# A change to a kernel

A Trainium2 kernel in raw Bass. Each change is traced through the code before it is run; then its result is given, and at the end why.

## The inputs

From the reference program:

~~~python
kernel_name = 'mk_flamingo_gated_d2_seqx_r8_71bb53'
~~~

The reference program's inputs, by name, type and shape:

~~~text
x: float32 [16, 64, 512]
ctx_1024: float32 [16, 64, 128]
_lenS2: int32 [16]
mask_SxS2_ff0: float32 [64, 64]
g_xattn: float32 [2]
g_ffn: float32 [2]
L0_xattn_L_sy: float32 [64, 64]
L0_xattn_L_gy_w: float32 [64, 128]
L0_xattn_L_gy_b: float32 [64]
L0_xattn_L_yy_w: float32 [512, 64]
L0_xattn_L_yy_b: float32 [512]
L0_xattn_L_ys: float32 [256, 512]
L0_xattn_L_ss: float32 [256, 64]
L0_xattn_L_gs_w: float32 [256, 128]
L0_xattn_L_gs_b: float32 [256]
L0_xattn_Wa_s: float32 [64, 64]
L0_xattn_Wa_h: float32 [64, 128]
L0_xattn_ba: float32 [64]
L0_xattn_conv_w: float32 [10, 1, 101]
L0_xattn_Wa_f: float32 [64, 10]
L0_xattn_va: float32 [64]
L0_ffn_gate_w: float32 [16, 512]
L0_ffn_bias: float32 [16]
L0_ffn_Wg: float32 [16, 256, 512]
L0_ffn_Wu: float32 [16, 256, 512]
L0_ffn_Wd: float32 [16, 512, 256]
L0_ffn_Sg: float32 [256, 512]
L0_ffn_Su: float32 [256, 512]
L0_ffn_Sd: float32 [512, 256]
L1_ffn_gate_w: float32 [16, 512]
L1_ffn_w_gate_up: float32 [16, 256, 512]
L1_ffn_w_down: float32 [16, 512, 128]
L1_ffn_shared_w_gate_up: float32 [1024, 512]
L1_ffn_shared_w_down: float32 [512, 512]
~~~

## The kernel

This version passes the check below. Parts that the changes do not touch are left out, as marked.

~~~python
from contextlib import ExitStack
import numpy as np
import concourse.bass as bass
from concourse import mybir
ALU = mybir.AluOpType
ACT = mybir.ActivationFunctionType
AX = mybir.AxisListType
F32 = mybir.dt.float32
F16 = mybir.dt.float16
BF16 = mybir.dt.bfloat16
I32 = mybir.dt.int32
U32 = mybir.dt.uint32
P = 128
B, L, H = 16, 64, 512
T, D, HS = 64, 128, 64
A, FCH, KW = 64, 10, 101
NTOK = B * L
NT = NTOK // P
HC = H // P
PAD = 13
KWP = KW + 2 * PAD
NU = T // 2
UA = 12
CHUNKS = [(0, 6), (6, 12), (12, 22), (22, 32)]
E = 16
G, R, HD = 8, 4, 16
EPS = 1e-5
PSCALE = 1024.0
class Moe:
    def __init__(self, tag, inter, top, shared):
        self.tag, self.I, self.K, self.shared = tag, inter, top, shared
        self.IC = inter // P
        self.NB = NTOK * top // P + E - 1
        assert self.NB % 4 == 3
class Turn:
    def __init__(self, j, c):
        self.j, self.c = j, c
        self.par, self.slot = c % 2, c % 4
        self.n = 4 * j + c
        self.h = 2 * j + c // 2
        self.q = j + c // 4
    def next(self, d=1):
        return Turn(self.j, self.c + d)
MOES = [Moe("f0", 256, 4, 1), Moe("f1", 128, 2, 2)]
NEG = -1e30
def constants():
    p = np.arange(P)
    cols = {
        "ident": np.eye(P),
        "dmask": (p[:, None] // B == np.arange(8)[None, :]),
        "bsel": (p[:, None] % B == np.arange(B)[None, :]),
        "bdmask": (p[:, None] // T == np.arange(B)[None, :] // 8),
        "tcount": np.broadcast_to(np.arange(T)[None, :], (P, T)),
        "half": np.full((P, 2 * NT), -0.5),
        "ones": np.ones((P, P)),
# ... lines 56 to 69 left out
def build(nc, a, out, stage):
    _, where = constants()
    with ExitStack() as ctx:
        def sb(name, shape, dt=F32):
            return ctx.enter_context(nc.sbuf_tensor(name, shape, dt))
        def ps(name, shape=(P, 512)):
            return ctx.enter_context(nc.psum_tensor(name, list(shape), F32))
        def sem(name):
            return ctx.enter_context(nc.semaphore(name))
        bank = [ps(f"bank{i}") for i in range(8)]
        const = sb("const", [P, sum(n for _, n in where.values())])
        def cn(name, rows=P):
            at, n = where[name]
            return const[0:rows, at:at + n]
        ident = cn("ident")
# ... lines 85 to 98 left out
        lss = sb("lss", [HS, 4 * HS])
        lgs = sb("lgs", [D, 4 * HS])
        gsb = sb("gsb", [HS, 4])
        wasT = sb("wasT", [HS, 2, A])
# ... lines 103 to 115 left out
        toepA = toep_w[:, 0:2048].bitcast(BF16)
        toepB = toep_w[:, 2048:4096].bitcast(BF16)
        ctx3 = sb("ctx3", [P, 3, 8 * D], BF16)
        ctxr = sb("ctxr", [P, 8 * D])
        comb_d = nc.dram_tensor("comb_d", [P + T, A], F32).ap()
        enc = sb("enc", [P, NU * B])
        pre = region[0:HS, 8192:12288].rearrange("p (l g b) -> p l g b", l=L, g=4)
        ghist = sb("ghist", [D, L, B])
        shist = sb("shist", [HS, L + 1, B])
        prebuf = sb("prebuf", [HS, 4, B])
        s2 = sb("s2", [HS, B])
        c2 = sb("c2", [HS, B])
        al2 = sb("al2", [P, 2, B], F16)
        alr = sb("alr", [P, B])
        alr2 = sb("alr2", [P, B])
        encloc = sb("encloc", [P, NU * B])
        pact = sb("pact", [P, NU * B])
        th = sb("th", [P, NU * B])
# ... lines 134 to 136 left out
        rinv = sb("rinv", [B, 1])
        pn = sb("pn", [P, 2 * T])
        ae = sb("ae", [P, 2, B], F16)
        gT = sb("gT", [D, B])
        tg = sb("tg", [HS, 4, B])
        la = sb("la", [HS, B])
        lb = sb("lb", [HS, B])
# ... lines 144 to 156 left out
        NYG = 8
        yrow = [hidT[:, i // 2, (i % 2) * H:(i % 2 + 1) * H] for i in range(NYG)]
        NBM = MOES[0].NB
        KM = MOES[0].K
# ... lines 161 to 195 left out
        hd = [nc.dram_tensor(f"hid_d{m}", [NTOK, H], F32).ap() for m in range(2)]
        yd = [nc.dram_tensor(f"y_d{m}", [mo.NB * P, H], F32).ap() for m, mo in enumerate(MOES)]
# ... lines 198 to 205 left out
        aT = [x[:, :].rearrange("p (c t) -> p c t", c=4) for x in (enc, th)]
        arec = [sb(f"arec{i}", [P, P]) for i in range(2)]
        attT = region[:, 8192:12288].rearrange("p (r t) -> p r t", r=R)
        def loc(u0, u1):
            return bank[0][:, u0 * B:u1 * B] if u0 < UA else bank[7][:, (u0 - UA) * B:(u1 - UA) * B]
        SW, EB, AT, GT, RG = bank[1], bank[3], bank[4], bank[5], bank[6]
        names = """x_in w_in dchain achain  rstd_rdy hid_rdy tr_rdy tr_used pre_mm pre_used toep_mm comb_rdy comb_st toep_in toep_hi toep_rest ctx_hi ctx_rest
        enc_mm enc_used w_ready init_rdy loc_rdy sw_rdy pact_rdy th_rdy al_rdy eb_rdy nmax_rdy p_rdy r_rdy at_rdy ae_rdy
        alT_rdy gt_rdy gT_rdy rg_rdy tg_rdy c2_rdy tc_rdy s_rdy prebuf_rdy ghist_rdy shist_rdy pb_free
        yg_mm yg_rdy y_mm x1_rdy out_done stat_rdy
        qkv_rdy as_mm  smx_rdy am_rdy aexp_rdy at_mm aT_rdy ao_mm ao_used attb_mm att_x""".split()
# ... lines 217 to 222 left out
        WLOADS = [(const[:, :], a["const"]), (ctxT[:, :, :], a["ctxT"]), (ctxP[:, :, :], a["ctxP"]), (lens_i[:, :], a["lens"]),
# ... lines 224 to 230 left out
        NW = len(WLOADS) + 3
        @block.sync
        def _(sp):
            for i in range(NT):
                sp.dma_start(xres[:, i, :], a["x"][i * P:(i + 1) * P, :]).then_inc(s["x_in"], 16)
            for dst, src in WLOADS:
                sp.dma_start(dst, src).then_inc(s["w_in"], 16)
            sp.wait_ge(s["init_rdy"], 1)
            sp.dma_start(convp[:, PAD:PAD + KW], a["convw"]).then_inc(s["w_in"], 16)
            sp.dma_start(va2[0:A, 1:2], a["va"]).then_inc(s["w_in"], 16)
# ... lines 241 to 247 left out
            def mixture(m):
# ... lines 249 to 257 left out
                for i in range(NT):
                    sp.wait_ge(s["hid_rdy"], (2 * m + 1) * NT + i + 1)
                    sp.dma_start(hd[m][i * P:(i + 1) * P, :], hid[:, i, :]).then_inc(q("hid_st"), 16)
                sp.wait_ge(q("eb_rdy"), 1)
                sp.wait_ge(q("sh_o"), NT * mo.shared)
                def weights(b):
                    sp.wait_ge(q("o_mm"), b.n + 1)
                    e = sp.value_load(ebi[0:1, bass.ds(b.n, 1)], min_val=0, max_val=E - 1)
                    sp.dma_start(wbuf1[b.slot][:, :, 0:2 * mo.I], a[f"w1_{m}"][bass.ds(e, 1)].rearrange("x p c n -> (x p) c n")).then_inc(q(f"w_in{b.slot}"), 16)
                    sp.dma_start(wbuf2[b.slot][:, 0:mo.IC, :], a[f"w2_{m}"][bass.ds(e, 1)].rearrange("x p c n -> (x p) c n")).then_inc(q(f"w_in{b.slot}"), 16)
                def store(b):
                    sp.wait_ge(q("ob_rdy"), b.n + 2)
                    sp.dma_start(yd[m][bass.ds(b.n * P, P), :], ob[b.par][:, :]).then_inc(q(f"ob_st{b.par}"), 16)
                def step(b, more=True):
                    if more:
                        weights(b.next(3))
                    store(b)
# ... lines 275 to 289 left out
        def _(v):
            ch = [0]
            def link(ins):
                ch[0] += 1
                ins.then_inc(s["dchain"], 1)
                v.wait_ge(s["dchain"], ch[0])
# ... lines 296 to 300 left out
            v.memset(pn[:, :], 0.0)
            link(v.memset(yg[HS:HS + 1, :], 1.0))
            v.memset(prebuf[:, 0, 0:1], 0.0).then_inc(s["init_rdy"], 1)
            v.memset(alr[:, :], 0.0).then_inc(s["alT_rdy"], 1)
            v.memset(alr2[:, :], 0.0).then_inc(s["s_rdy"], 1)
            def layernorm_stats():
                for i in range(NT):
                    ins = v.bn_stats(stats[:, i, :], xres[:, i, :])
                link(ins)
                for i in range(NT):
                    ins = v.bn_aggr(mv[:, i, :], stats[:, i, :])
                link(ins)
                v.tensor_scalar(vareps[:, :], mv[:, :, 1], EPS, None, ALU.add).then_inc(s["stat_rdy"], 1)
            def layernorm_apply(n):
                v.wait_ge(s["rstd_rdy"], n)
                if n >= 3:
                    v.wait_ge(s["f0_hid_st"], 16 * NT)
                for i in range(NT):
                    src, dst = xres[:, i, :], hid[:, i, :]
                    if n == 3:
                        src = src.rearrange("p (g r d) -> p g r d", g=G, r=R)
                        dst = dst.rearrange("p (r g d) -> p g r d", g=G, r=R)
                    v.tensor_scalar(dst, src, mv[:, i, 0:1], rstd[:, i:i + 1], ALU.subtract,
                                    ALU.mult).then_inc(s["hid_rdy"], 1)
            def transposed(n):
                for i in range(NT):
                    v.wait_ge(s["tr_rdy"], (n - 1) * NT + i + 1)
                    src = bank[i % 2][:, :].rearrange("p (c t) -> p c t", c=HC)
                    if n == 3:
                        dst = hidT[:, :, :].rearrange("p c t -> p (c t)").rearrange(
                            "p (b c l) -> p c l b", b=B, c=HC)[:, :, i * 8:(i + 1) * 8, :]
                        for c in range(HC):
                            ins = v.tensor_copy(dst[:, c], src[:, c].rearrange("p (l b) -> p l b", b=B))
                        ins.then_inc(s["tr_used"], 1)
                    else:
                        v.tensor_copy(hidT[:, :, i * P:(i + 1) * P], src).then_inc(s["tr_used"], 1)
# ... lines 337 to 347 left out
            link(v.memset(nmax[:, :], 0.0))
            v.tensor_scalar(maskb[:, :], cn("tcount", B), lens_f[:, 0:1], NEG, ALU.is_ge, ALU.mult).then_inc(s["w_ready"], 1)
            for n in range(8):
                g, hf = n // 2, n % 2
                v.wait_ge(s["pre_mm"], n + 1)
                v.tensor_scalar(pre[:, hf * 32:(hf + 1) * 32, g, :],
                                bank[n % 2][0:HS, :].rearrange("p (l b) -> p l b", b=B), gsb[:, g:g + 1],
                                2.0 if g == 2 else 1.0, ALU.add, ALU.mult).then_inc(s["pre_used"], 1)
            v.wait_ge(s["enc_mm"], 1)
            v.tensor_scalar(enc[:, :], bank[2][:, :], bacol[:, 0:1], None, ALU.add).then_inc(s["enc_used"], 1)
            v.wait_ge(s["toep_mm"], 1)
            v.tensor_scalar(comb[0:KWP, :], bank[3][0:KWP, 0:A], 1.0 / PSCALE, None, ALU.mult).then_inc(s["comb_rdy"], 1)
            cflat = ctxP[:, :, :].rearrange("p j d -> p (j d)")
            v.tensor_scalar(cflat, cflat, 1.0 / PSCALE, None, ALU.mult).then_inc(s["ctx_rest"], 1)
            v.wait_ge(s["ctx_hi"], 1)
            v.tensor_tensor(ctxr[:, :], cflat, ctx3[:, 0, :], ALU.subtract).then_inc(s["ctx_rest"], 1)
            v.wait_ge(s["ctx_hi"], 2)
            v.tensor_tensor(ctx3[:, 2, :], ctxr[:, :], ctx3[:, 1, :], ALU.subtract).then_inc(s["ctx_rest"], 1)
            v.wait_ge(s["toep_hi"], 1)
            v.tensor_tensor(tr_f[T:P, :], tr_f[T:P, :], toepA[T:P, :], ALU.subtract).then_inc(s["toep_rest"], 1)
            v.wait_ge(s["toep_hi"], 2)
            v.tensor_tensor(toepB[T:P, :], tr_f[T:P, :], toepA[T:P, :], ALU.subtract).then_inc(s["toep_rest"], 1)
            v.wait_ge(s["loc_rdy"], 1)
            link(v.tensor_tensor(encloc[:, 0:UA * B], enc[:, 0:UA * B], loc(0, UA), ALU.add))
            base = ch[0]
            PER = 5
            with v.Fori(0, L) as l:
                k = [0]
                def clink(ins):
                    k[0] += 1
                    ins.then_inc(s["dchain"], 1)
                    v.wait_ge(s["dchain"], base + l * PER + k[0])
                v.wait_ge(s["sw_rdy"], l + 1)
                for n, (u0, u1) in enumerate(CHUNKS):
                    if u0 == UA:
                        v.wait_ge(s["loc_rdy"], 2 * l + 2)
                        clink(v.tensor_tensor(encloc[:, UA * B:], enc[:, UA * B:], loc(UA, NU), ALU.add))
                    sl = slice(u0 * B, u1 * B)
                    v.tensor_tensor(pact[:, sl].rearrange("p (u b) -> p u b", b=B),
                                    encloc[:, sl].rearrange("p (u b) -> p u b", b=B),
                                    SW[:, 0:B].unsqueeze(1).broadcast_to([P, u1 - u0, B]), ALU.add).then_inc(s["pact_rdy"], 1)
                v.wait_ge(s["eb_rdy"], l + 1)
                v.tensor_reduce(nmax[:, :], EB[0:B, 0:T], AX.X, ALU.max, negate=True).then_inc(s["nmax_rdy"], 1)
                v.wait_ge(s["p_rdy"], l + 1)
                clink(v.reciprocal(rinv[:, :], psum_e[:, :]))
                v.tensor_scalar(pn[0:B, :].rearrange("p (r t) -> p r t", r=2), prob[:, :].unsqueeze(1).broadcast_to([B, 2, T]),
                                rinv[:, 0:1], PSCALE, ALU.mult, ALU.mult).then_inc(s["r_rdy"], 1)
                v.wait_ge(s["at_rdy"], l + 1)
                v.tensor_copy(al2[:, 0, :], AT[:, 0:B]).then_inc(s["al_rdy"], 1)
                v.wait_ge(s["al_rdy"], l + 1)
                clink(v.tensor_tensor(al2[:, 1, :], AT[:, 0:B], al2[:, 0, :], ALU.subtract))
                v.tensor_tensor(ae[:, :, :], al2[:, :, :], cn("bdmask").unsqueeze(1).broadcast_to([P, 2, B]),
                                ALU.mult).then_inc(s["ae_rdy"], 1)
                v.wait_ge(s["gt_rdy"], l + 1)
                v.wait_ge(s["ghist_rdy"], l + 1)
                v.tensor_reduce(gT[:, :], GT[:, 0:2 * B].rearrange("p (s b) -> p b s", s=2), AX.X,
                                ALU.add).then_inc(s["gT_rdy"], 1)
                v.wait_ge(s["loc_rdy"], 2 * l + 3)
                clink(v.tensor_tensor(encloc[:, 0:UA * B], enc[:, 0:UA * B], loc(0, UA), ALU.add))
                v.wait_ge(s["tg_rdy"], l + 1)
                v.scalar_tensor_tensor(la[:, :], tg[:, 0, :], 1.0, tg[:, 2, :], ALU.add, ALU.mult)
                clink(v.scalar_tensor_tensor(lb[:, :], tg[:, 1, :], 1.0, c2[:, :], ALU.add, ALU.mult))
                v.scalar_tensor_tensor(c2[:, :], lb[:, :], 0.5, la[:, :], ALU.mult, ALU.add).then_inc(s["c2_rdy"], 1)
                v.wait_ge(s["tc_rdy"], l + 1)
                v.wait_ge(s["shist_rdy"], l + 1)
                v.scalar_tensor_tensor(s2[:, :], tg[:, 3, :], 1.0, tc[:, :], ALU.add, ALU.mult).then_inc(s["s_rdy"], 1)
                assert k[0] == PER
            ch[0] += L * PER
# ... lines 416 to 422 left out
            def route(m):
                mo = MOES[m]
                K, NB, NK = mo.K, mo.NB, NT * mo.K
# ... lines 426 to 432 left out
                else:
# ... lines 434 to 436 left out
                    v.tensor_tensor(sc2[:, :, :], lg, smax[:, :].unsqueeze(2).broadcast_to([P, NT, E]),
                                    ALU.subtract).then_inc(q("exp_in"), 1)
                    v.wait_ge(q("act_done"), 1)
                    link(v.tensor_reduce(wsum[:, :], sc[:, :, :], AX.X, ALU.add))
# ... lines 441 to 477 left out
                v.tensor_scalar(ebi[:, 0:NB], ebf[:, 0:NB], float(E - 1), None, ALU.min).then_inc(q("eb_rdy"), 1)
# ... lines 479 to 503 left out
            def shared(m):
                mo = MOES[m]
                q = lambda n: s[f"{mo.tag}_{n}"]
                N = NT * mo.shared
                def inner(n):
                    p_ = n % 2
                    hb = bank[p_]
                    v.wait_ge(q("sh_th"), n + 1)
                    link(v.scalar_tensor_tensor(ga[p_][:, :], gth[p_][:, :], 1.0, hb[:, 0:256], ALU.add, ALU.mult))
                    v.tensor_tensor(zb[p_][:, :], ga[p_][:, :], hb[:, 256:512], ALU.mult).then_inc(q("sh_z"), 1)
                def outer(n):
                    p_ = n % 2
                    v.wait_ge(q("sh_zt"), n + 1)
                    v.tensor_copy(zT[p_][:, :, :], bank[2][:, 0:256].rearrange("p (c t) -> p c t", c=2)).then_inc(q("sh_ztr"), 1)
                    v.wait_ge(q("sh_o"), n + 1)
                    i = n % NT
                    if n >= NT:
                        v.wait_ge(q("sh_x"), n - NT + 1)
                    v.scalar_tensor_tensor(xres[:, i, :], bank[3 + p_][:, :], halfg[:, 2 + m:3 + m], xres[:, i, :],
                                           ALU.mult, ALU.add).then_inc(q("sh_x"), 1)
# ... lines 524 to 528 left out
            def experts(m):
                mo = MOES[m]
                I, IC = mo.I, mo.IC
                q = lambda n: s[f"{mo.tag}_{n}"]
                base = ch[0]
                def inner(b):
                    v.wait_ge(q("th_rdy"), b.n + 1)
                    v.scalar_tensor_tensor(ga[b.par][:, 0:I], gth[b.par][:, 0:I], 1.0, bank[2 + b.par][:, 0:I], ALU.add,
                                           ALU.mult).then_inc(s["dchain"], 1)
                    v.wait_ge(s["dchain"], base + 1 + b.n)
                    v.tensor_tensor(zb[b.par][:, 0:I], ga[b.par][:, 0:I], bank[2 + b.par][:, I:2 * I], ALU.mult).then_inc(q("z_rdy"), 1)
                def outer(b):
                    v.wait_ge(q("zt_mm"), b.n + 1)
                    v.tensor_copy(zT[b.par][:, 0:IC, :], bank[4][:, 0:I].rearrange("p (c t) -> p c t", c=IC)).then_inc(q("zt_rdy"), 1)
                def step(b, first=False):
                    if not first:
                        outer(b.next(-1))
                    inner(b)
# ... lines 547 to 567 left out
            def attention():
                base = ch[0]
                def scores(n, par):
                    v.wait_ge(s["as_mm"], n + 1)
                    v.wait_ge(s["aexp_rdy"], n + 1)
                    sb_ = bank[par][:, :].rearrange("p (g t) -> p g t", g=G)
                    v.tensor_tensor(sm[par][:, :, :], sb_, amask[:, :].unsqueeze(1).broadcast_to([P, G, T]),
                                    ALU.add).then_inc(s["smx_rdy"], 1)
                    v.wait_ge(s["smx_rdy"], n + 1)
                    v.tensor_reduce(amax[par][:, :], sm[par][:, :, :], AX.X, ALU.max).then_inc(s["dchain"], 1)
                    v.wait_ge(s["dchain"], base + 1 + n)
                    v.tensor_tensor(sm[par][:, :, :], sm[par][:, :, :], amax[par][:, :].unsqueeze(2).broadcast_to([P, G, T]),
                                    ALU.subtract).then_inc(s["am_rdy"], 1)
                def norm(n, par, b, rp):
                    v.wait_ge(s["ao_mm"], n + 5)
                    v.reciprocal(arec[par][:, :], bank[4 + par][:, P:2 * P]).then_inc(s["ao_used"], 1)
                    v.wait_ge(s["ao_used"], 2 * n + 5)
                    dst = attT[:, :, :].rearrange("p r (l b) -> p b r l", b=B)[:, bass.ds(b, 1), 2 * rp:2 * rp + 2, :]
                    v.tensor_tensor(dst, bank[4 + par][:, 0:P].rearrange("p (x r l) -> p x r l", x=1, r=2),
                                    arec[par][:, :].rearrange("p (x r l) -> p x r l", x=1, r=2), ALU.mult).then_inc(s["ao_used"], 1)
                def step(n, q_, b, first=False, last=False):
                    if not last:
                        scores(n, q_ % 2)
                    if not first:
                        norm(n - 2, q_ % 2, b - 1, q_ % 2)
                N = 2 * B
# ... lines 594 to 629 left out
        def _(g):
            def rstds(n):
                g.wait_ge(s["stat_rdy"], n)
                g.tensor_tensor(rstd[:, :], vareps[:, :], cn("half")[:, 0:NT], ALU.pow).then_inc(s["rstd_rdy"], 1)
            g.wait_ge(s["w_in"], 16 * NW)
            rstds(1)
            g.wait_ge(s["pre_used"], 8)
            g.wait_ge(s["init_rdy"], 1)
            g.memset(shist[:, 0, :], 0.0).then_inc(s["shist_rdy"], 1)
            g.memset(ghist[:, 0, :], 0.0).then_inc(s["ghist_rdy"], 1)
            g.wait_ge(s["pb_free"], 1)
            g.tensor_copy(prebuf[:, :, :], pre[:, 0, :, :]).then_inc(s["prebuf_rdy"], 1)
            def keep(l):
                g.wait_ge(s["gT_rdy"], l + 1)
                g.tensor_copy(ghist[:, l, :], gT[:, :]).then_inc(s["ghist_rdy"], 1)
                g.wait_ge(s["s_rdy"], l + 2)
                g.tensor_copy(shist[:, l + 1, :], s2[:, :]).then_inc(s["shist_rdy"], 1)
            with g.Fori(0, L - 1) as l:
                g.wait_ge(s["pb_free"], l + 2)
                g.tensor_copy(prebuf[:, :, :], pre[:, l + 1, :, :]).then_inc(s["prebuf_rdy"], 1)
                keep(l)
            keep(L - 1)
# ... lines 652 to 670 left out
                def batch(b, par):
                    g.wait_ge(s["ao_mm"], 2 * b + 2)
                    g.tensor_copy(qb[par][:, :], qT[:, bass.ds(b, 1), :].rearrange("p x y -> p (x y)"))
                    g.tensor_tensor(kb[par][:, :, :], ctxT[:, :, bass.ds(b, 1)].rearrange("p t x -> p x t").broadcast_to([P, G, T]),
                                    cn("gmask").unsqueeze(2).broadcast_to([P, G, T]), ALU.mult)
                    g.tensor_tensor(vb[par][:, :], ctxD[:, bass.ds(b, 1), :].rearrange("p x y -> p (x y)"), cn("vmask"),
                                    ALU.mult).then_inc(s["qkv_rdy"], 1)
# ... lines 678 to 687 left out
        def _(c):
            c.preload_act_table(ACT.Tanh)
            c.wait_ge(s["w_in"], 16 * NW)
            c.activation(gates_g[:, :], gates_g[:, :], ACT.Tanh).then_inc(s["achain"], 1)
            c.wait_ge(s["ctx_rest"], 1)
            c.copy(ctx3[:, 0, :], ctxP[:, :, :].rearrange("p j d -> p (j d)")).then_inc(s["ctx_hi"], 1)
            c.wait_ge(s["ctx_rest"], 2)
            c.copy(ctx3[:, 1, :], ctxr[:, :]).then_inc(s["ctx_hi"], 1)
            c.wait_ge(s["toep_in"], 32)
            c.copy(toepA[:, :], tr_f[:, :]).then_inc(s["toep_hi"], 1)
            c.wait_ge(s["toep_rest"], 1)
            c.copy(toepA[T:P, :], tr_f[T:P, :]).then_inc(s["toep_hi"], 1)
            with c.Fori(0, L) as l:
                for n, (u0, u1) in enumerate(CHUNKS):
                    c.wait_ge(s["pact_rdy"], 4 * l + n + 1)
                    c.activation(th[:, u0 * B:u1 * B], pact[:, u0 * B:u1 * B], ACT.Tanh).then_inc(s["th_rdy"], 1)
                c.wait_ge(s["nmax_rdy"], l + 1)
                c.activation(prob[:, :], EB[0:B, 0:T], ACT.Exp, bias=nmax[:, 0:1],
                             accum_out=psum_e[:, :]).then_inc(s["p_rdy"], 1)
                c.wait_ge(s["rg_rdy"], l + 1)
                c.activation(tg[:, :, :], RG[0:HS, 0:4 * B].rearrange("p (g b) -> p g b", g=4), ACT.Tanh,
                             scale=0.5).then_inc(s["tg_rdy"], 1)
                c.wait_ge(s["c2_rdy"], l + 1)
                c.activation(tc[:, :], c2[:, :], ACT.Tanh, scale=0.5).then_inc(s["tc_rdy"], 1)
            for n in range(2):
                c.wait_ge(s["yg_mm"], n + 1)
                c.activation(yg[0:HS, n * 512:(n + 1) * 512], bank[2 + n][0:HS, :], ACT.Tanh,
                             bias=gyb[:, 0:1]).then_inc(s["yg_rdy"], 1)
            def mixture(m):
                mo = MOES[m]
                I = mo.I
                q = lambda n: s[f"{mo.tag}_{n}"]
                lg = bank[6][:, 0:NT * E].rearrange("p (i e) -> p i e", e=E)
                if m == 0:
                    c.wait_ge(q("logit_mm"), 1)
                    c.activation(sc[:, :, :], lg, ACT.Tanh, scale=0.5).then_inc(q("act_done"), 1)
                else:
                    c.wait_ge(q("exp_in"), 1)
                    c.activation(sc[:, :, :], sc2[:, :, :], ACT.Exp).then_inc(q("act_done"), 1)
                for n in range(NT * mo.shared):
                    c.wait_ge(q("sh_mm"), n + 1)
                    if n >= 2:
                        c.wait_ge(q("sh_z"), n - 1)
                    c.activation(gth[n % 2][:, :], bank[n % 2][:, 0:256], ACT.Tanh, scale=0.5).then_inc(q("sh_th"), 1)
                def turned(b):
                    c.wait_ge(q("xt_mm"), b.n + 3)
                    c.copy(xgT[b.par][:, :, :], bank[b.par][:, :].rearrange("p (c t) -> p c t", c=HC)).then_inc(q("xt_rdy"), 1)
                def inner(b):
                    c.wait_ge(q("h_mm"), b.n + 1)
                    c.activation(gth[b.par][:, 0:I], bank[2 + b.par][:, 0:I], ACT.Tanh, scale=0.5).then_inc(q("th_rdy"), 1)
                def out_(b):
                    c.wait_ge(q("o_mm"), b.n + 5)
                    c.wait_ge(q(f"ob_st{b.par}"), 16 * (b.h + 1))
                    c.mul(ob[b.par][:, :], bank[5][:, :], 0.5).then_inc(q("ob_rdy"), 1)
                def step(b, first=False, last=False):
                    if not last:
                        turned(b.next())
                    if not first:
                        out_(b.next(-1))
                    inner(b)
# ... lines 748 to 758 left out
            def attention():
                def probs(n, par):
                    c.wait_ge(s["am_rdy"], n + 1)
                    c.activation(ap_[par][:, :], sm[par][:, :, :].rearrange("p g t -> p (g t)"), ACT.Exp).then_inc(s["aexp_rdy"], 1)
                def turned(n, par):
                    c.wait_ge(s["at_mm"], n + 1)
                    c.copy(aT[par][:, :, :], bank[2 + par][:, :].rearrange("p (c t) -> p c t", c=4)).then_inc(s["aT_rdy"], 1)
                def step(n, q_, first=False, last=False):
                    if not last:
                        probs(n, q_ % 2)
                    if not first:
                        turned(n - 1, (q_ + 1) % 2)
                N = 2 * B
# ... lines 772 to 783 left out
        def _(t):
            def turn_hidden(n):
                for i in range(NT):
                    t.wait_ge(s["hid_rdy"], (n - 1) * NT + i + 1)
                    if i >= 2:
                        t.wait_ge(s["tr_used"], (n - 1) * NT + i - 1)
                    for c in range(HC):
                        ins = t.transpose(bank[i % 2][:, c * P:(c + 1) * P], hid[:, i, c * P:(c + 1) * P], ident)
                    ins.then_inc(s["tr_rdy"], 1)
            t.wait_ge(s["w_in"], 16 * NW)
            turn_hidden(1)
            t.wait_ge(s["w_ready"], 1)
            t.wait_ge(s["tr_used"], NT)
            for n in range(8):
# ... lines 798 to 804 left out
            for t2 in range(2):
                ins = t.matmul(bank[2][t2 * A:(t2 + 1) * A, :], wahT[:, :], ctxT[:, 1 - t2:T:2, :], start=True, stop=True)
            ins.then_inc(s["enc_mm"], 1)
            t.matmul(bank[3][0:KWP, 0:A], convp[:, :], wafT[:, :], start=True, stop=True).then_inc(s["toep_mm"], 1)
            t.wait_ge(s["pre_used"], 8)
            t.wait_ge(s["enc_used"], 1)
            t.wait_ge(s["comb_rdy"], 1)
            t.wait_ge(s["ctx_rest"], 3)
            t.wait_ge(s["toep_rest"], 2)
            t.transpose(bank[7][0:B, 0:B], ident[0:B, 0:B], ident[0:B, 0:B]).then_inc(s["pb_free"], 1)
            def locations(us, parts=3, first=0):
                for u in us:
                    w = slice((NU - 1 - u) * P, (NU - u) * P)
                    dst = loc(u, u + 1)
                    if first == 0:
                        t.matmul(dst, toepA[:, w], al2[:, 0, :], start=(u in (0, UA)), stop=False)
                        ins = t.matmul(dst, toepB[T:P, w], al2[T:P, 0, :], start=False, stop=False)
                    if parts == 3:
                        ins = t.matmul(dst, toepA[:, w], al2[:, 1, :], start=False, stop=(u in (UA - 1, NU - 1)))
                return ins
            U0, U2 = 9, 27
            t.wait_ge(s["alT_rdy"], 1)
            locations(range(0, UA)).then_inc(s["loc_rdy"], 1)
            locations(range(UA, U2))
            with t.Fori(0, L) as l:
                t.wait_ge(s["prebuf_rdy"], l + 1)
                t.wait_ge(s["s_rdy"], l + 1)
                t.matmul(SW[:, 0:B], wasT[:, :, :].rearrange("p r a -> p (r a)"), s2[:, :], start=True,
                         stop=True).then_inc(s["sw_rdy"], 1)
                locations(range(U2, NU)).then_inc(s["loc_rdy"], 1)
                t.matmul(EB[0:B, 0:T], ident[0:B, 0:B], maskb[:, :], start=True, stop=False)
                for n, (u0, u1) in enumerate(CHUNKS):
                    t.wait_ge(s["th_rdy"], 4 * l + n + 1)
                    for u in range(u0, u1):
                        ins = t.matmul(EB[0:B, 2 * u:2 * u + 2], th[:, u * B:(u + 1) * B], va2[:, :], start=False, stop=(u == NU - 1))
                ins.then_inc(s["eb_rdy"], 1)
                t.matmul(RG[0:HS, 0:4 * B], ident[0:HS, 0:HS], prebuf[:, :, :].rearrange("p g b -> p (g b)"), start=True, stop=False)
                for g in range(4):
                    ins = t.matmul(RG[0:HS, g * B:(g + 1) * B], lss[:, g * HS:(g + 1) * HS], s2[:, :], start=False, stop=False)
                ins.then_inc(s["pb_free"], 1)
                t.wait_ge(s["r_rdy"], l + 1)
                t.transpose(AT[:, 0:P], pn[:, :], ident).then_inc(s["at_rdy"], 1)
                t.wait_ge(s["al_rdy"], l + 1)
                locations(range(0, U0), parts=2)
                t.wait_ge(s["ae_rdy"], l + 1)
                for j in range(8):
                    for k in range(3):
                        ins = t.matmul(GT[:, 0:2 * B].rearrange("p (s b) -> p s b", s=2)[:, :, j:B:8],
                                       ctx3[:, k, j * D:(j + 1) * D], ae[:, :, j:B:8], start=(k == 0), stop=(k == 2))
                ins.then_inc(s["gt_rdy"], 1)
                locations(range(0, U0), first=2)
                locations(range(U0, UA)).then_inc(s["loc_rdy"], 1)
                t.wait_ge(s["gT_rdy"], l + 1)
                for g in range(4):
                    ins = t.matmul(RG[0:HS, g * B:(g + 1) * B], lgs[:, g * HS:(g + 1) * HS], gT[:, :], start=False,
                                   stop=(g == 3))
                ins.then_inc(s["rg_rdy"], 1)
                locations(range(UA, U2))
            locations(range(U2, NU))
            t.wait_ge(s["ghist_rdy"], L + 1)
            t.wait_ge(s["shist_rdy"], L)
            for n in range(2):
                t.matmul(bank[2 + n][0:HS, :], lgyT[:, :], ghist[:, n * 32:(n + 1) * 32, :], start=True, stop=False)
                t.matmul(bank[2 + n][0:HS, :], lsyT[:, :], shist[:, n * 32:(n + 1) * 32, :], start=False,
                         stop=True).then_inc(s["yg_mm"], 1)
            for i in range(NT):
                t.wait_ge(s["yg_rdy"], i // 4 + 1)
                if i >= 2:
                    t.wait_ge(s["x1_rdy"], i - 1)
                t.matmul(bank[i % 2][:, :], yg[:, i * P:(i + 1) * P], yyT[:, :], start=True, stop=True).then_inc(s["y_mm"], 1)
            def mixture(m):
                mo = MOES[m]
                I, IC, K, NB = mo.I, mo.IC, mo.K, mo.NB
# ... lines 878 to 884 left out
                def sh_in(n):
                    h, i, p_ = n // NT, n % NT, n % 2
                    t.wait_ge(q("sw_in"), 32 * mo.shared)
                    if n >= 2:
                        t.wait_ge(q("sh_z"), n - 1)
                    for c in range(HC):
                        ins = t.matmul(bank[p_][:, :], hidT[:, c, i * P:(i + 1) * P], wbuf1[h][:, c, :], start=(c == 0),
                                       stop=(c == HC - 1))
                    ins.then_inc(q("sh_mm"), 1)
                def sh_turn(n):
                    t.wait_ge(q("sh_z"), n + 1)
                    if n >= 1:
                        t.wait_ge(q("sh_ztr"), n)
                    for c in range(2):
                        ins = t.transpose(bank[2][:, c * P:(c + 1) * P], zb[n % 2][:, c * P:(c + 1) * P], ident)
                    ins.then_inc(q("sh_zt"), 1)
                def sh_out(n):
                    t.wait_ge(q("sh_ztr"), n + 1)
                    if n >= 2:
                        t.wait_ge(q("sh_x"), n - 1)
                    for c in range(2):
                        ins = t.matmul(bank[3 + n % 2][:, :], zT[n % 2][:, c, :], wbuf2[n // NT][:, c, :], start=(c == 0),
                                       stop=(c == 1))
                    ins.then_inc(q("sh_o"), 1)
                t.wait_ge(q("route_oh"), 1)
                rhs = msum[:, :, :].rearrange("p i e -> p (i e)")
                t.matmul(bank[7][:, 0:NT * E], cn("before"), rhs, start=True, stop=True)
                t.matmul(bank[7][:, NT * E:2 * NT * E], cn("ones"), rhs, start=True, stop=True).then_inc(q("pos_mm"), 1)
                for n in range(NT * K):
                    t.wait_ge(q("hot_rdy"), n + 1)
                    t.matmul(bank[6][:, 0:2 * NB], lowhot[n % 4][:, :], highhot[n % 4][:, :, 0:NB], start=(n == 0),
                             stop=(n == NT * K - 1)).then_inc(q("hot_mm"), 1)
                N = NT * mo.shared
# ... lines 918 to 924 left out
                def turn(b):
                    t.wait_ge(q(f"xg_in{b.par}"), 16 * (b.h + 1))
                    for c in range(HC):
                        ins = t.transpose(bank[b.par][:, c * P:(c + 1) * P], xg[b.par][:, c * P:(c + 1) * P], ident)
                    ins.then_inc(q("xt_mm"), 1)
                def inner(b):
                    t.wait_ge(q(f"w_in{b.slot}"), 32 * (b.q + 1))
                    t.wait_ge(q("xt_rdy"), b.n + 1)
                    for c in range(HC):
                        ins = t.matmul(bank[2 + b.par][:, 0:2 * I], xgT[b.par][:, c, :], wbuf1[b.slot][:, c, 0:2 * I], start=(c == 0),
                                       stop=(c == HC - 1))
                    ins.then_inc(q("h_mm"), 1)
                def zturn(b):
                    t.wait_ge(q("z_rdy"), b.n + 1)
                    for c in range(IC):
                        ins = t.transpose(bank[4][:, c * P:(c + 1) * P], zb[b.par][:, c * P:(c + 1) * P], ident)
                    ins.then_inc(q("zt_mm"), 1)
                def outer(b):
                    t.wait_ge(q("zt_rdy"), b.n + 1)
                    t.wait_ge(q("ob_rdy"), b.n + 1)
                    for c in range(IC):
                        ins = t.matmul(bank[5][:, :], zT[b.par][:, c, :], wbuf2[b.slot][:, c, :], start=(c == 0), stop=(c == IC - 1))
                    ins.then_inc(q("o_mm"), 1)
                def step(b, first=False, last=False):
                    if not last:
                        turn(b.next())
                    if not first:
                        zturn(b.next(-1))
                    inner(b)
                    if not first:
                        outer(b.next(-1))
# ... lines 956 to 966 left out
            def attention():
                def scores(n, par, bpar, b, rp):
                    t.wait_ge(s["qkv_rdy"], b + 1)
                    t.matmul(bank[par][:, :], qb[bpar][:, rp * P:(rp + 1) * P], kb[bpar][:, :, :], start=True,
                             stop=True).then_inc(s["as_mm"], 1)
                def turn(n, par):
                    t.wait_ge(s["aexp_rdy"], n + 3)
                    for c in range(4):
                        ins = t.transpose(bank[2 + par][:, c * P:(c + 1) * P], ap_[par][:, c * P:(c + 1) * P], ident)
                    ins.then_inc(s["at_mm"], 1)
                def values(n, par, bpar):
                    t.wait_ge(s["aT_rdy"], n + 1)
                    t.wait_ge(s["ao_used"], 2 * n + 2)
                    for c in range(4):
                        t.matmul(bank[4 + par][32 * c:32 * c + 32, 0:P], vb[bpar][:, 32 * c:32 * c + 32], aT[par][:, c, :],
                                 start=True, stop=True)
                    for c in range(4):
                        ins = t.matmul(bank[4 + par][32 * c:32 * c + 32, P:2 * P], cn("vmask")[:, 0:32], aT[par][:, c, :],
                                       start=True, stop=True)
                    ins.then_inc(s["ao_mm"], 1)
                def step(n, q_, b, bq, scr=True, trn=True, val=True):
                    if scr:
                        scores(n, q_ % 2, bq % 2, b, q_ % 2)
                    if trn:
                        turn(n - 1, (q_ + 1) % 2)
                    if val:
                        values(n - 2, q_ % 2, (bq + 1) % 2)
                N = 2 * B
# ... lines 995 to 1016 left out
def up_layout(w):
    n, rows, _ = w.shape
    return w.reshape(n, rows, HC, P).transpose(0, 3, 2, 1)
def down_layout(w):
    n, _, inner = w.shape
    return w.reshape(n, H, inner // P, P).transpose(0, 3, 2, 1)
def kernel(**inp):
# ... lines 1024 to 1063 left out
    aps = {k: nc.dram_tensor("in_" + k, list(x.shape), mybir.dt.from_np(x.dtype), kind="ExternalInput").ap()
           for k, x in arrays.items()}
    out = nc.dram_tensor("out_0", [NTOK, H], F32, kind="ExternalOutput").ap()
# ... lines 1067 to 1070 left out
~~~

## The check

Each version is built for the chip and then run in the instruction-level simulator with its race detector on. The run must end, and the outputs must be finite and agree with the reference within bounds. A version can fail by a data race, a semaphore race, a deadlock, NaN or inf, wrong values, a read of memory that it has not written, or a refusal by the build. The simulator fills memory that was never written with NaN and refuses most reads of bytes that still belong to an earlier tile.

## Change 1, to the kernel above

~~~diff
--- before.py
+++ after.py
@@ -49,7 +49,6 @@
         "ident": np.eye(P),
         "dmask": (p[:, None] // B == np.arange(8)[None, :]),
         "bsel": (p[:, None] % B == np.arange(B)[None, :]),
-        "bdmask": (p[:, None] // T == np.arange(B)[None, :] // 8),
         "tcount": np.broadcast_to(np.arange(T)[None, :], (P, T)),
         "half": np.full((P, 2 * NT), -0.5),
         "ones": np.ones((P, P)),
@@ -116,18 +115,16 @@
         toepA = toep_w[:, 0:2048].bitcast(BF16)
         toepB = toep_w[:, 2048:4096].bitcast(BF16)
         ctx3 = sb("ctx3", [P, 3, 8 * D], BF16)
-        ctxr = sb("ctxr", [P, 8 * D])
         comb_d = nc.dram_tensor("comb_d", [P + T, A], F32).ap()
         enc = sb("enc", [P, NU * B])
         pre = region[0:HS, 8192:12288].rearrange("p (l g b) -> p l g b", l=L, g=4)
         ghist = sb("ghist", [D, L, B])
+        ctxr = ghist[:, :, :].rearrange("p l b -> p (l b)")
         shist = sb("shist", [HS, L + 1, B])
         prebuf = sb("prebuf", [HS, 4, B])
         s2 = sb("s2", [HS, B])
         c2 = sb("c2", [HS, B])
         al2 = sb("al2", [P, 2, B], F16)
-        alr = sb("alr", [P, B])
-        alr2 = sb("alr2", [P, B])
         encloc = sb("encloc", [P, NU * B])
         pact = sb("pact", [P, NU * B])
         th = sb("th", [P, NU * B])
@@ -137,6 +134,8 @@
         rinv = sb("rinv", [B, 1])
         pn = sb("pn", [P, 2 * T])
         ae = sb("ae", [P, 2, B], F16)
+        enc3 = sb("enc3", [P, 3, NU * B], BF16)
+        identb = sb("identb", [P, P], BF16)
         gT = sb("gT", [D, B])
         tg = sb("tg", [HS, 4, B])
         la = sb("la", [HS, B])
@@ -206,11 +205,14 @@
         aT = [x[:, :].rearrange("p (c t) -> p c t", c=4) for x in (enc, th)]
         arec = [sb(f"arec{i}", [P, P]) for i in range(2)]
         attT = region[:, 8192:12288].rearrange("p (r t) -> p r t", r=R)
+        RO = bank[2]
+        def gate(g):
+            return RO[0:HS, 0:B] if g == 3 else RG[0:HS, g * B:(g + 1) * B]
         def loc(u0, u1):
             return bank[0][:, u0 * B:u1 * B] if u0 < UA else bank[7][:, (u0 - UA) * B:(u1 - UA) * B]
         SW, EB, AT, GT, RG = bank[1], bank[3], bank[4], bank[5], bank[6]
         names = """x_in w_in dchain achain  rstd_rdy hid_rdy tr_rdy tr_used pre_mm pre_used toep_mm comb_rdy comb_st toep_in toep_hi toep_rest ctx_hi ctx_rest
-        enc_mm enc_used w_ready init_rdy loc_rdy sw_rdy pact_rdy th_rdy al_rdy eb_rdy nmax_rdy p_rdy r_rdy at_rdy ae_rdy
+        enc_mm enc_used w_ready init_rdy loc_rdy th_rdy al_rdy eb_rdy nmax_rdy p_rdy r_rdy at_rdy ae_rdy
         alT_rdy gt_rdy gT_rdy rg_rdy tg_rdy c2_rdy tc_rdy s_rdy prebuf_rdy ghist_rdy shist_rdy pb_free
         yg_mm yg_rdy y_mm x1_rdy out_done stat_rdy
         qkv_rdy as_mm  smx_rdy am_rdy aexp_rdy at_mm aT_rdy ao_mm ao_used attb_mm att_x""".split()
@@ -301,8 +303,9 @@
             v.memset(pn[:, :], 0.0)
             link(v.memset(yg[HS:HS + 1, :], 1.0))
             v.memset(prebuf[:, 0, 0:1], 0.0).then_inc(s["init_rdy"], 1)
-            v.memset(alr[:, :], 0.0).then_inc(s["alT_rdy"], 1)
-            v.memset(alr2[:, :], 0.0).then_inc(s["s_rdy"], 1)
+            v.memset(ae[:, :, :], 0.0).then_inc(s["alT_rdy"], 1)
+            v.memset(toepB[0:T, :], 0.0)
+            v.memset(prebuf[:, 1, 0:1], 0.0).then_inc(s["s_rdy"], 1)
             def layernorm_stats():
                 for i in range(NT):
                     ins = v.bn_stats(stats[:, i, :], xres[:, i, :])
@@ -363,29 +366,23 @@
             v.tensor_tensor(ctxr[:, :], cflat, ctx3[:, 0, :], ALU.subtract).then_inc(s["ctx_rest"], 1)
             v.wait_ge(s["ctx_hi"], 2)
             v.tensor_tensor(ctx3[:, 2, :], ctxr[:, :], ctx3[:, 1, :], ALU.subtract).then_inc(s["ctx_rest"], 1)
+            v.tensor_copy(identb[:, :], ident)
+            link(v.tensor_copy(enc3[:, 0, :], enc[:, :]))
+            link(v.tensor_tensor(encloc[:, :], enc[:, :], enc3[:, 0, :], ALU.subtract))
+            link(v.tensor_copy(enc3[:, 1, :], encloc[:, :]))
+            v.tensor_tensor(enc3[:, 2, :], encloc[:, :], enc3[:, 1, :], ALU.subtract)
             v.wait_ge(s["toep_hi"], 1)
             v.tensor_tensor(tr_f[T:P, :], tr_f[T:P, :], toepA[T:P, :], ALU.subtract).then_inc(s["toep_rest"], 1)
             v.wait_ge(s["toep_hi"], 2)
             v.tensor_tensor(toepB[T:P, :], tr_f[T:P, :], toepA[T:P, :], ALU.subtract).then_inc(s["toep_rest"], 1)
-            v.wait_ge(s["loc_rdy"], 1)
-            link(v.tensor_tensor(encloc[:, 0:UA * B], enc[:, 0:UA * B], loc(0, UA), ALU.add))
             base = ch[0]
-            PER = 5
+            PER = 2
             with v.Fori(0, L) as l:
                 k = [0]
                 def clink(ins):
                     k[0] += 1
                     ins.then_inc(s["dchain"], 1)
                     v.wait_ge(s["dchain"], base + l * PER + k[0])
-                v.wait_ge(s["sw_rdy"], l + 1)
-                for n, (u0, u1) in enumerate(CHUNKS):
-                    if u0 == UA:
-                        v.wait_ge(s["loc_rdy"], 2 * l + 2)
-                        clink(v.tensor_tensor(encloc[:, UA * B:], enc[:, UA * B:], loc(UA, NU), ALU.add))
-                    sl = slice(u0 * B, u1 * B)
-                    v.tensor_tensor(pact[:, sl].rearrange("p (u b) -> p u b", b=B),
-                                    encloc[:, sl].rearrange("p (u b) -> p u b", b=B),
-                                    SW[:, 0:B].unsqueeze(1).broadcast_to([P, u1 - u0, B]), ALU.add).then_inc(s["pact_rdy"], 1)
                 v.wait_ge(s["eb_rdy"], l + 1)
                 v.tensor_reduce(nmax[:, :], EB[0:B, 0:T], AX.X, ALU.max, negate=True).then_inc(s["nmax_rdy"], 1)
                 v.wait_ge(s["p_rdy"], l + 1)
@@ -394,20 +391,23 @@
                                 rinv[:, 0:1], PSCALE, ALU.mult, ALU.mult).then_inc(s["r_rdy"], 1)
                 v.wait_ge(s["at_rdy"], l + 1)
                 v.tensor_copy(al2[:, 0, :], AT[:, 0:B]).then_inc(s["al_rdy"], 1)
-                v.wait_ge(s["al_rdy"], l + 1)
-                clink(v.tensor_tensor(al2[:, 1, :], AT[:, 0:B], al2[:, 0, :], ALU.subtract))
-                v.tensor_tensor(ae[:, :, :], al2[:, :, :], cn("bdmask").unsqueeze(1).broadcast_to([P, 2, B]),
-                                ALU.mult).then_inc(s["ae_rdy"], 1)
+                halves = [(slice(h * T, (h + 1) * T), slice(h * 8, (h + 1) * 8)) for h in range(2)]
+                for r_, b_ in halves:
+                    v.tensor_copy(ae[r_, 0, b_], AT[r_, b_])
+                v.wait_ge(s["al_rdy"], 2 * l + 1)
+                for r_, b_ in halves:
+                    ins = v.tensor_tensor(ae[r_, 1, b_], AT[r_, b_], al2[r_, 0, b_], ALU.subtract)
+                ins.then_inc(s["ae_rdy"], 1)
+                v.tensor_tensor(al2[:, 1, :], AT[:, 0:B], al2[:, 0, :], ALU.subtract).then_inc(s["al_rdy"], 1)
                 v.wait_ge(s["gt_rdy"], l + 1)
                 v.wait_ge(s["ghist_rdy"], l + 1)
                 v.tensor_reduce(gT[:, :], GT[:, 0:2 * B].rearrange("p (s b) -> p b s", s=2), AX.X,
                                 ALU.add).then_inc(s["gT_rdy"], 1)
-                v.wait_ge(s["loc_rdy"], 2 * l + 3)
-                clink(v.tensor_tensor(encloc[:, 0:UA * B], enc[:, 0:UA * B], loc(0, UA), ALU.add))
-                v.wait_ge(s["tg_rdy"], l + 1)
+                v.wait_ge(s["tg_rdy"], 2 * l + 1)
                 v.scalar_tensor_tensor(la[:, :], tg[:, 0, :], 1.0, tg[:, 2, :], ALU.add, ALU.mult)
                 clink(v.scalar_tensor_tensor(lb[:, :], tg[:, 1, :], 1.0, c2[:, :], ALU.add, ALU.mult))
                 v.scalar_tensor_tensor(c2[:, :], lb[:, :], 0.5, la[:, :], ALU.mult, ALU.add).then_inc(s["c2_rdy"], 1)
+                v.wait_ge(s["tg_rdy"], 2 * l + 2)
                 v.wait_ge(s["tc_rdy"], l + 1)
                 v.wait_ge(s["shist_rdy"], l + 1)
                 v.scalar_tensor_tensor(s2[:, :], tg[:, 3, :], 1.0, tc[:, :], ALU.add, ALU.mult).then_inc(s["s_rdy"], 1)
@@ -636,6 +636,7 @@
             g.wait_ge(s["pre_used"], 8)
             g.wait_ge(s["init_rdy"], 1)
             g.memset(shist[:, 0, :], 0.0).then_inc(s["shist_rdy"], 1)
+            g.wait_ge(s["ctx_rest"], 3)
             g.memset(ghist[:, 0, :], 0.0).then_inc(s["ghist_rdy"], 1)
             g.wait_ge(s["pb_free"], 1)
             g.tensor_copy(prebuf[:, :, :], pre[:, 0, :, :]).then_inc(s["prebuf_rdy"], 1)
@@ -699,14 +700,17 @@
             c.copy(toepA[T:P, :], tr_f[T:P, :]).then_inc(s["toep_hi"], 1)
             with c.Fori(0, L) as l:
                 for n, (u0, u1) in enumerate(CHUNKS):
-                    c.wait_ge(s["pact_rdy"], 4 * l + n + 1)
-                    c.activation(th[:, u0 * B:u1 * B], pact[:, u0 * B:u1 * B], ACT.Tanh).then_inc(s["th_rdy"], 1)
+                    if u0 in (0, UA):
+                        c.wait_ge(s["loc_rdy"], 2 * l + 1 + (u0 == UA))
+                    c.activation(th[:, u0 * B:u1 * B], loc(u0, u1), ACT.Tanh).then_inc(s["th_rdy"], 1)
                 c.wait_ge(s["nmax_rdy"], l + 1)
                 c.activation(prob[:, :], EB[0:B, 0:T], ACT.Exp, bias=nmax[:, 0:1],
                              accum_out=psum_e[:, :]).then_inc(s["p_rdy"], 1)
-                c.wait_ge(s["rg_rdy"], l + 1)
-                c.activation(tg[:, :, :], RG[0:HS, 0:4 * B].rearrange("p (g b) -> p g b", g=4), ACT.Tanh,
+                c.wait_ge(s["rg_rdy"], 2 * l + 1)
+                c.activation(tg[:, 0:3, :], RG[0:HS, 0:3 * B].rearrange("p (g b) -> p g b", g=3), ACT.Tanh,
                              scale=0.5).then_inc(s["tg_rdy"], 1)
+                c.wait_ge(s["rg_rdy"], 2 * l + 2)
+                c.activation(tg[:, 3, :], RO[0:HS, 0:B], ACT.Tanh, scale=0.5).then_inc(s["tg_rdy"], 1)
                 c.wait_ge(s["c2_rdy"], l + 1)
                 c.activation(tc[:, :], c2[:, :], ACT.Tanh, scale=0.5).then_inc(s["tc_rdy"], 1)
             for n in range(2):
@@ -817,34 +821,44 @@
                     w = slice((NU - 1 - u) * P, (NU - u) * P)
                     dst = loc(u, u + 1)
                     if first == 0:
-                        t.matmul(dst, toepA[:, w], al2[:, 0, :], start=(u in (0, UA)), stop=False)
-                        ins = t.matmul(dst, toepB[T:P, w], al2[T:P, 0, :], start=False, stop=False)
+                        t.matmul(dst, toepA[:, w], al2[:, 0, :], start=False, stop=False)
+                        ins = t.matmul(dst, toepB[:, w], al2[:, 0, :], start=False, stop=False)
                     if parts == 3:
-                        ins = t.matmul(dst, toepA[:, w], al2[:, 1, :], start=False, stop=(u in (UA - 1, NU - 1)))
+                        ins = t.matmul(dst, toepA[:, w], al2[:, 1, :], start=False, stop=False)
                 return ins
+            def state(u0, u1):
+                t.matmul(loc(u0, u1).rearrange("p (u b) -> p u b", b=B), wasT[:, :, :].rearrange("p r a -> p (r a)"),
+                         s2[:, :].unsqueeze(1).broadcast_to([HS, u1 - u0, B]), start=False, stop=True).then_inc(s["loc_rdy"], 1)
+            def encoder(u0, u1):
+                for k in range(3):
+                    t.matmul(loc(u0, u1), identb[:, :], enc3[:, k, u0 * B:u1 * B], start=(k == 0), stop=False)
             U0, U2 = 9, 27
             t.wait_ge(s["alT_rdy"], 1)
-            locations(range(0, UA)).then_inc(s["loc_rdy"], 1)
-            locations(range(UA, U2))
+            encoder(0, UA)
+            encoder(UA, NU)
+            locations(range(0, U2))
             with t.Fori(0, L) as l:
                 t.wait_ge(s["prebuf_rdy"], l + 1)
                 t.wait_ge(s["s_rdy"], l + 1)
-                t.matmul(SW[:, 0:B], wasT[:, :, :].rearrange("p r a -> p (r a)"), s2[:, :], start=True,
-                         stop=True).then_inc(s["sw_rdy"], 1)
-                locations(range(U2, NU)).then_inc(s["loc_rdy"], 1)
+                state(0, UA)
+                locations(range(U2, NU))
+                state(UA, NU)
                 t.matmul(EB[0:B, 0:T], ident[0:B, 0:B], maskb[:, :], start=True, stop=False)
                 for n, (u0, u1) in enumerate(CHUNKS):
                     t.wait_ge(s["th_rdy"], 4 * l + n + 1)
                     for u in range(u0, u1):
                         ins = t.matmul(EB[0:B, 2 * u:2 * u + 2], th[:, u * B:(u + 1) * B], va2[:, :], start=False, stop=(u == NU - 1))
                 ins.then_inc(s["eb_rdy"], 1)
-                t.matmul(RG[0:HS, 0:4 * B], ident[0:HS, 0:HS], prebuf[:, :, :].rearrange("p g b -> p (g b)"), start=True, stop=False)
+                t.matmul(RG[0:HS, 0:3 * B], ident[0:HS, 0:HS], prebuf[:, 0:3, :].rearrange("p g b -> p (g b)"), start=True, stop=False)
+                t.matmul(RO[0:HS, 0:B], ident[0:HS, 0:HS], prebuf[:, 3, :], start=True, stop=False)
                 for g in range(4):
-                    ins = t.matmul(RG[0:HS, g * B:(g + 1) * B], lss[:, g * HS:(g + 1) * HS], s2[:, :], start=False, stop=False)
+                    ins = t.matmul(gate(g), lss[:, g * HS:(g + 1) * HS], s2[:, :], start=False, stop=False)
                 ins.then_inc(s["pb_free"], 1)
+                encoder(0, UA)
                 t.wait_ge(s["r_rdy"], l + 1)
                 t.transpose(AT[:, 0:P], pn[:, :], ident).then_inc(s["at_rdy"], 1)
-                t.wait_ge(s["al_rdy"], l + 1)
+                encoder(UA, NU)
+                t.wait_ge(s["al_rdy"], 2 * l + 1)
                 locations(range(0, U0), parts=2)
                 t.wait_ge(s["ae_rdy"], l + 1)
                 for j in range(8):
@@ -852,15 +866,17 @@
                         ins = t.matmul(GT[:, 0:2 * B].rearrange("p (s b) -> p s b", s=2)[:, :, j:B:8],
                                        ctx3[:, k, j * D:(j + 1) * D], ae[:, :, j:B:8], start=(k == 0), stop=(k == 2))
                 ins.then_inc(s["gt_rdy"], 1)
+                t.wait_ge(s["al_rdy"], 2 * l + 2)
                 locations(range(0, U0), first=2)
-                locations(range(U0, UA)).then_inc(s["loc_rdy"], 1)
+                locations(range(U0, UA))
                 t.wait_ge(s["gT_rdy"], l + 1)
                 for g in range(4):
-                    ins = t.matmul(RG[0:HS, g * B:(g + 1) * B], lgs[:, g * HS:(g + 1) * HS], gT[:, :], start=False,
-                                   stop=(g == 3))
-                ins.then_inc(s["rg_rdy"], 1)
+                    ins = t.matmul(gate(g), lgs[:, g * HS:(g + 1) * HS], gT[:, :], start=False, stop=(g >= 2))
+                    if g >= 2:
+                        ins.then_inc(s["rg_rdy"], 1)
                 locations(range(UA, U2))
-            locations(range(U2, NU))
+            for u0, u1 in ((0, UA), (UA, NU)):
+                state(u0, u1)
             t.wait_ge(s["ghist_rdy"], L + 1)
             t.wait_ge(s["shist_rdy"], L)
             for n in range(2):
~~~

### Trace

**Step 1. The hunks.**
- Constants: `bdmask` is dropped.
- Buffers: `ctxr` becomes a view of `ghist`; `alr`, `alr2` go; `enc3` (BF16) and `identb` come.
- `RO = bank[2]` and `gate(g)` are added. Semaphores `sw_rdy` and `pact_rdy` are removed.
- DVE setup: memsets of `ae`, `toepB[0:T]`, `prebuf[:, 1, 0:1]`.
- DVE pre-loop: `identb` and `enc3` are built, and the `loc_rdy` wait and add go. `PER` is 2.
- DVE loop: the `pact` block goes; `ae` is written by halves; `al_rdy` and `tg_rdy` count two per trip.
- GpSimd: a `ctx_rest` wait precedes the `ghist` memset.
- ACT: tanh reads `loc(...)` directly; `tg` comes in two parts, from RG and RO.
- PE: `encoder` and `state` are added, `toepB` is full height, gates are split over banks 6 and 2, and `state` runs again after the loop.

**Step 2. `ctxr` over `ghist`.** `ghist` is [128, 64, 16], 1024 columns, and 8*D is 1024. Does the memset of `ghist[:, 0, :]` hit live `ctxr` bytes? The last reader is the DVE subtract into `ctx3[:, 2, :]`, which makes `ctx_rest` 3; ACT's read precedes it through `ctx_hi` 2. `g.wait_ge(s["ctx_rest"], 3)` closes it. None of the producers of that count waits on a later GpSimd instruction, so no cycle arises.

**Step 3. `enc3` and `enc`.** The wait on `loc_rdy` that used to order DVE's read of `enc` behind its write is gone. DVE now waits `ctx_hi` 2 first. ACT makes that after `ctx_rest` 2, a DVE increment issued later than the write of `enc`; the Trainium skill calls the VectorE queue strict FIFO. The `enc3` parts are joined by `link`. The last part, `enc3[:, 2]`, is followed on DVE by the `toep_rest` increments, and PE waits `toep_rest` 2 before `encoder`. `identb` is covered likewise.

**Step 4. Counts.** The clinks per trip are the reciprocal and `lb`: two, equal to `PER`. For l=0 `al_rdy` goes 1 then 2, and PE waits 1 then 2; for l=63, 127 then 128. `rg_rdy` rises at g==2 and g==3, waited as 2l+1 and 2l+2; `tg_rdy` matches. `loc_rdy` rises twice per trip from `state`; ACT waits 2l+1 at u0=0 and 2l+2 at u0=12. All have one incrementing engine and agree.

**Step 5. `ae` and `al2`.** Half 0 is rows 0-63, columns 0-7; half 1 is rows 64-127, columns 8-15; this is the old mask, and the memset supplies the zeros elsewhere. Each `tensor_tensor` has one PSUM input. Does DVE overwrite `ae` or `al2` while PE reads? DVE writes them after `at_rdy`, whose transpose follows on PE every location and GT matmul that read the old values. PE matmuls complete in program order, so that is ordered. AT is rewritten only after `r_rdy` of the next trip, which DVE issues after its AT reads.

**Step 6. Banks 0 and 7.** `encoder` with k==0 starts bank 0 columns 0-191 and bank 7 columns 0-319; all later matmuls accumulate. In a middle trip, l=30, ACT reads both banks before the `th_rdy` count 124, which PE waits for before EB ends, and `encoder(0, UA)` comes after that. While ACT reads bank 0, PE writes bank 7 and bank 3. Ordered and disjoint. `toepB[0:T]` is zeroed before `toep_rest`, so the full-height product adds zero there. Whether other data shares those bytes depends on lines left out.

**Step 7. `state` inside the loop.** It reads `s2` after `s_rdy` l+1. The next DVE write of `s2` waits `tg_rdy` 2l+2, which needs the gate matmuls issued after `state` on PE. Ordered for every trip.

**Step 8. `state` after the loop.** The lines are `for u0, u1 in ((0, UA), (UA, NU)): state(u0, u1)`, placed before `t.wait_ge(s["ghist_rdy"], L + 1)`. What orders their read of `s2` against DVE's write at l=63? DVE's write waits `tg_rdy` 128, `tc_rdy` 64 and `shist_rdy` 64, then makes `s_rdy` 65. PE's last wait in trip 63 is `gT_rdy` 64, met before the gate matmuls. After them it issues `locations(range(UA, U2))`, 45 matmuls, then the two `state` calls. No wait on `s_rdy` 65 stands between. In the other direction, DVE's write depends on `rg_rdy` 128 only, which precedes the `state` matmuls on PE. So a PE read of `s2` and a DVE write of the same bytes have no order either way. The finding does not depend on the unused value of those sums.

**Step 9. Bank 2 after the loop.** ACT reads `RO[0:HS, 0:B]` at l=63 after `rg_rdy` 128. PE then writes `bank[2][0:HS, :]` for n=0 in the `yg` section. Its waits are `ghist_rdy` 65 and `shist_rdy` 64. The first comes from `keep(63)`'s copy of `gT`, after `gT_rdy` 64, earlier than the gate matmuls. The second is 1 from the memset plus `keep(0)` to `keep(62)`, so it needs only `s_rdy` 64, from trip 62. Neither follows ACT's trip-63 read of RO. Before the change the gates sat in bank 6 alone, so these waits did not have to cover it. This is a second unordered pair, a PE write against a ScalarE read in one bank and quadrant, which the skill's PSUM page names a collision.

**Step 10. Remaining places.** In the loop, RO is restarted at l+1 only after `s_rdy` l+2, which follows both `tg` reads. The first `prebuf` copy waits `pb_free`, which follows later DVE counts, so the added memset is ordered. The broadcast of `s2` as moving operand, 20*16 = 320 columns, fits a bank. The unseen parts of mixture and attention are not judged.

**Step 11. Weighing.** Two unordered pairs remain, both at the last trip's end: `s2` between PE's trailing `state` and DVE's final write, met first, then bank 2 between the `yg` matmul and ACT's last RO read. The first lacks any semaphore path on every schedule. No deadlock, count error or wrong layout was found to come sooner. The forecast is a data race.

Verdict before the run: it fails with a data race (chance of passing: 6 in 100).

### Result

The version failed with a data race.

~~~text
RaceCondition: Single-core race (core 0)
WRITE(s2) without proper synchronization with prior op READ(s2) which is PE instruction #11164, but this WRITE is only synchronized with PE instructions through #11118.
Prior Instruction I-3504 :  PE Matmult out=[dt.float32@bank0_set:[[512, 128], [1, 192]]] in=[dt.float32@s2_set:[[16, 64], [0, 12], [1, 16]], dt.float32@wasT_set:[[128, 64], [1, 128]]] start_tensor_calc=False stop_tensor_calc=True tile_size=(64, 128) tile_position=(0, 0)  update:S[loc_rdy]++1
Current Instruction I-920 : DVE TensorScalarPtr wait:S[shist_rdy]>=R[DVE_tmp_883] out=[dt.float32@s2_set:[[16, 64], [1, 16]]] in=[dt.float32@tg_set+48:[[64, 64], [1, 16]], 1, dt.float32@tc_set:[[16, 64], [1, 16]]] op0=AluOpType.add reverse0=False op1=AluOpType.mult reverse1=False apply_transpose=False is_tensor_scalar_addr=False is_scalar_tensor_tensor=True is_tensor_tensor_scan=False negate_second_output=False  update:S[s_rdy]++1
~~~

## Trying a fix

Step 8 found it: DVE's I-920 writes s2 while synchronized only through PE #11118, before the trailing state read, I-3504 (#11164). PE needs s_rdy at 65, one memset plus 64 trips; waiting there also closes step 9's bank 2 pair, through tg_rdy 128.

~~~diff
--- before.py
+++ after.py
@@ -876,4 +876,5 @@
                         ins.then_inc(s["rg_rdy"], 1)
                 locations(range(UA, U2))
+            t.wait_ge(s["s_rdy"], L + 1)
             for u0, u1 in ((0, UA), (UA, NU)):
                 state(u0, u1)
~~~

The wait puts both trailing reads of s2 after its last DVE write, and bank 2's reuse after ACT's last RO read, which that write awaited. The count L + 1 is reachable: DVE's last trip needs only rg_rdy 128 from PE, already issued, and shist_rdy 64 from GpSimd. A fault hidden in the later sections or in the accumulated values remains possible, but nothing printed points to one. Chance of passing: 88 in 100.

The patched version passed the check.

The patched version passed; it was not run on a chip. The run confirms the `s2` order; no run named the bank 2 pair, so that it needed a cure rests on the code. The forecast's "needs only rg_rdy 128 from PE" is false: DVE's last trip also waits on `eb_rdy`, `at_rdy` and `gt_rdy`, all raised earlier on PE, and on `ghist_rdy` from GpSimd; it is ACT that waits on `rg_rdy`, and DVE waits on ACT's `tg_rdy`. The patch cures both pairs.

## Why change 1 failed

The rule is the message's: a read and a write of the same bytes on two engines need an order one way or the other, and here no semaphore gave one. In the earlier passing kernel the tail was only `locations(range(U2, NU))`, which reads `al2`, so no such read existed.

On a chip this pair likely does no harm: in the printed lines nothing reads those last sums, and the `y_mm` matmul restarts bank 0 with `start=True`.

The trace in hindsight. The forecast of a data race was right, and step 8 decided it. The first result settles that step alone. Its "depends on `rg_rdy` 128 only" is too strong in the way of the forecast's sentence, but `rg_rdy` 128 is the latest PE increment that DVE's write needs, so the step's conclusion holds.

Step 9's second pair is not named by the message. The printed waits support it: `shist_rdy` 64 needs only `s_rdy` 64. The patched version does not have it, since `s_rdy` 65 follows DVE's wait on `tg_rdy` 128, which ACT raises by that read. Step 6 leaves possible other users of those bytes to left-out lines.

To carry over. When a loop body's head is repeated after the loop and gains a read of a buffer that another engine rewrites in the last trip, check that something still orders the peeled read against that rewrite, as the wait on `s_rdy` does at the loop's top.
